# MoE gather depth, the DVE tail of the expert loop (register loads, eviction and own-row accumulation), and moving half of the second attention's normalisation to the Pool engine

A Trainium2 kernel in raw Bass, reviewed for correctness before it was run.

## The reference

~~~python
import numpy as np
import jax
import jax.numpy as jnp
def _softmax(x, axis=-1):
    return jax.nn.softmax(x, axis=axis)
def _gelu(x):
    return jax.nn.gelu(x, approximate=True)
def _silu(x):
    return jax.nn.silu(x)
def _sigmoid(x):
    return jax.nn.sigmoid(x)
def _layernorm(x, axis=-1, eps=1e-05):
    m = jnp.mean(x, axis=axis, keepdims=True)
    v = jnp.var(x, axis=axis, keepdims=True)
    return (x - m) / jnp.sqrt(v + eps)
def _scatter_add(tgt, idx, src, axis=0):
    return tgt.at[idx].add(src)
def _segment_sum(src, seg, n):
    return jax.ops.segment_sum(src, seg, n)
kernel_name = 'mk_hybrid_d1_jaxref_r8_30f164'
def setup_inputs(seed: int=0):
    np.random.seed(seed)
    _w = jnp.asarray
    def _L0_attn_a_setup():
        import jax, jax.numpy as jnp
        import numpy as np
        B, S, D = (4, 256, 128)
        key = jax.random.key(seed)
        k1, k2, k3, k4 = jax.random.split(key, 4)
        x = jax.random.normal(k1, (B, S, D), dtype=jnp.float32)
        Qw = jax.random.normal(k2, (D, D), dtype=jnp.float32) / 40
        Kw = jax.random.normal(k3, (D, D), dtype=jnp.float32) / 40
        Vw = jax.random.normal(k4, (D, D), dtype=jnp.float32) / 40
        return {'x': x, 'Qw': Qw, 'Kw': Kw, 'Vw': Vw}
    _L0_attn_a_in = _L0_attn_a_setup()
    def _L0_attn_b_setup():
        import jax, jax.numpy as jnp
        import numpy as np
        B, T, D = (2, 256, 128)
        H = 16
        HD = D // H
        DL = 64
        NR = 64
        EPS = 1.1920929e-07
        def _rms_norm(x, w):
            ms = jnp.mean(jnp.square(x), axis=-1, keepdims=True)
            return x * jax.lax.rsqrt(ms + EPS) * w
        key = jax.random.key(seed)
        ks = jax.random.split(key, 10)
        s = 0.02
        return {'x': jax.random.normal(ks[0], (B, T, D), dtype=jnp.float32), 'W_DQ': jax.random.normal(ks[1], (DL, HD), dtype=jnp.float32) * s, 'W_UQ': jax.random.normal(ks[2], (HD, DL), dtype=jnp.float32) * s, 'W_DKV': jax.random.normal(ks[3], (2 * DL, HD), dtype=jnp.float32) * s, 'W_UKV': jax.random.normal(ks[4], (2 * HD, 2 * DL), dtype=jnp.float32) * s, 'W_QR': jax.random.normal(ks[5], (NR, HD), dtype=jnp.float32) * s, 'W_KR': jax.random.normal(ks[6], (NR, HD), dtype=jnp.float32) * s, 'W_O': jax.random.normal(ks[7], (HD, HD), dtype=jnp.float32) * s, 'q_norm_w': jnp.ones((HD,), dtype=jnp.float32), 'k_norm_w': jnp.ones((HD,), dtype=jnp.float32)}
    _L0_attn_b_in = _L0_attn_b_setup()
    def _L0_ffn_setup():
        import jax, jax.numpy as jnp
        import numpy as np
        B, S, H, NH, E, F = (4, 128, 128, 16, 8, 512)
        D = H // NH
        EPS = 1e-05
        def _layernorm(x, g, b):
            mu = jnp.mean(x, axis=-1, keepdims=True)
            var = jnp.var(x, axis=-1, keepdims=True)
            return (x - mu) * jax.lax.rsqrt(var + EPS) * g + b
        key = jax.random.key(seed)
        ks = jax.random.split(key, 16)
        s = 0.02
        return {'x': jax.random.normal(ks[0], (B, S, H), jnp.float32), 'ln1_g': jnp.ones((H,), jnp.float32), 'ln1_b': jnp.zeros((H,), jnp.float32), 'ln2_g': jnp.ones((H,), jnp.float32), 'ln2_b': jnp.zeros((H,), jnp.float32), 'wq': jax.random.normal(ks[1], (H, H), jnp.float32) * s, 'bq': jnp.zeros((H,), jnp.float32), 'wk': jax.random.normal(ks[2], (H, H), jnp.float32) * s, 'bk': jnp.zeros((H,), jnp.float32), 'wv': jax.random.normal(ks[3], (H, H), jnp.float32) * s, 'bv': jnp.zeros((H,), jnp.float32), 'wo': jax.random.normal(ks[4], (H, H), jnp.float32) * s, 'bo': jnp.zeros((H,), jnp.float32), 'gate_w': jax.random.normal(ks[5], (H, E), jnp.float32) * s, 'gate_b': jnp.zeros((E,), jnp.float32), 'w1': jax.random.normal(ks[6], (E, H, F), jnp.float32) * s, 'b1': jnp.zeros((E, F), jnp.float32), 'w2': jax.random.normal(ks[7], (E, F, H), jnp.float32) * s, 'b2': jnp.zeros((E, H), jnp.float32)}
    _L0_ffn_in = _L0_ffn_setup()
    _d = {'L0_attn_a_x': _L0_attn_a_in['x'], 'L0_attn_a_Qw': _L0_attn_a_in['Qw'], 'L0_attn_a_Kw': _L0_attn_a_in['Kw'], 'L0_attn_a_Vw': _L0_attn_a_in['Vw'], 'L0_attn_b_W_DQ': _L0_attn_b_in['W_DQ'], 'L0_attn_b_W_UQ': _L0_attn_b_in['W_UQ'], 'L0_attn_b_W_DKV': _L0_attn_b_in['W_DKV'], 'L0_attn_b_W_UKV': _L0_attn_b_in['W_UKV'], 'L0_attn_b_W_QR': _L0_attn_b_in['W_QR'], 'L0_attn_b_W_KR': _L0_attn_b_in['W_KR'], 'L0_attn_b_W_O': _L0_attn_b_in['W_O'], 'L0_attn_b_q_norm_w': _L0_attn_b_in['q_norm_w'], 'L0_attn_b_k_norm_w': _L0_attn_b_in['k_norm_w'], 'L0_ffn_ln1_g': _L0_ffn_in['ln1_g'], 'L0_ffn_ln1_b': _L0_ffn_in['ln1_b'], 'L0_ffn_ln2_g': _L0_ffn_in['ln2_g'], 'L0_ffn_ln2_b': _L0_ffn_in['ln2_b'], 'L0_ffn_wq': _L0_ffn_in['wq'], 'L0_ffn_bq': _L0_ffn_in['bq'], 'L0_ffn_wk': _L0_ffn_in['wk'], 'L0_ffn_bk': _L0_ffn_in['bk'], 'L0_ffn_wv': _L0_ffn_in['wv'], 'L0_ffn_bv': _L0_ffn_in['bv'], 'L0_ffn_wo': _L0_ffn_in['wo'], 'L0_ffn_bo': _L0_ffn_in['bo'], 'L0_ffn_gate_w': _L0_ffn_in['gate_w'], 'L0_ffn_gate_b': _L0_ffn_in['gate_b'], 'L0_ffn_w1': _L0_ffn_in['w1'], 'L0_ffn_b1': _L0_ffn_in['b1'], 'L0_ffn_w2': _L0_ffn_in['w2'], 'L0_ffn_b2': _L0_ffn_in['b2']}
    _x0 = _d['L0_attn_a_x']
    _d['L0_attn_a_x'] = jax.random.normal(jax.random.fold_in(jax.random.key(seed), 1), (8, 256, 128), dtype=_x0.dtype)
    del _x0
    return _d
def reference(L0_attn_a_x, L0_attn_a_Qw, L0_attn_a_Kw, L0_attn_a_Vw, L0_attn_b_W_DQ, L0_attn_b_W_UQ, L0_attn_b_W_DKV, L0_attn_b_W_UKV, L0_attn_b_W_QR, L0_attn_b_W_KR, L0_attn_b_W_O, L0_attn_b_q_norm_w, L0_attn_b_k_norm_w, L0_ffn_ln1_g, L0_ffn_ln1_b, L0_ffn_ln2_g, L0_ffn_ln2_b, L0_ffn_wq, L0_ffn_bq, L0_ffn_wk, L0_ffn_bk, L0_ffn_wv, L0_ffn_bv, L0_ffn_wo, L0_ffn_bo, L0_ffn_gate_w, L0_ffn_gate_b, L0_ffn_w1, L0_ffn_b1, L0_ffn_w2, L0_ffn_b2):
    def _L0_attn_a_ref(x, Qw, Kw, Vw):
        import jax, jax.numpy as jnp
        import numpy as np
        B, S, D = (4, 256, 128)
        Q = x @ Qw
        K = x @ Kw
        V = x @ Vw
        d = x.shape[-1]
        S_len = x.shape[-2]
        mask = jnp.where(jnp.tril(jnp.ones((S_len, S_len), dtype=x.dtype)) == 0, -jnp.inf, 0.0).astype(x.dtype)
        scores = jnp.einsum('bqd,bkd->bqk', Q, K) / jnp.sqrt(jnp.asarray(d, x.dtype))
        scores = scores + mask
        attn = jax.nn.softmax(scores, axis=-1)
        return jnp.einsum('bqk,bkd->bqd', attn, V)
    def _L0_attn_b_ref(x, W_DQ, W_UQ, W_DKV, W_UKV, W_QR, W_KR, W_O, q_norm_w, k_norm_w):
        import jax, jax.numpy as jnp
        import numpy as np
        B, T, D = (2, 256, 128)
        H = 16
        HD = D // H
        DL = 64
        NR = 64
        EPS = 1.1920929e-07
        def _rms_norm(x, w):
            ms = jnp.mean(jnp.square(x), axis=-1, keepdims=True)
            return x * jax.lax.rsqrt(ms + EPS) * w
        b, t, d = x.shape
        scale = HD ** (-0.5)
        xh = x.reshape(b, t, H, HD).transpose(0, 2, 1, 3)
        c_q = jnp.einsum('bhtd,ld->bhtl', xh, W_DQ)
        q_c = jnp.einsum('bhtl,dl->bhtd', c_q, W_UQ)
        q_c_norm = _rms_norm(q_c, q_norm_w)
        q_r = jnp.einsum('bhtd,rd->bhtr', q_c_norm, W_QR)
        q = jnp.concatenate([q_c_norm, q_r], axis=-1)
        c_kv = jnp.einsum('bhtd,ld->bhtl', xh, W_DKV)
        kv = jnp.einsum('bhtl,dl->bhtd', c_kv, W_UKV)
        k_c, v_c = (kv[..., :HD], kv[..., HD:])
        k_c_norm = _rms_norm(k_c, k_norm_w)
        k_r = jnp.einsum('bhtd,rd->bhtr', xh, W_KR)
        k = jnp.concatenate([k_c_norm, k_r], axis=-1)
        scores = jnp.einsum('bhqd,bhkd->bhqk', q, k) * scale
        causal = jnp.triu(jnp.full((t, t), -jnp.inf, dtype=scores.dtype), k=1)
        attn = jax.nn.softmax(scores + causal, axis=-1)
        ctx = jnp.einsum('bhqk,bhkd->bhqd', attn, v_c)
        out = jnp.einsum('bhtd,od->bhto', ctx, W_O)
        return out.transpose(0, 2, 1, 3).reshape(b, t, d)
    def _L0_ffn_ref(x, ln1_g, ln1_b, ln2_g, ln2_b, wq, bq, wk, bk, wv, bv, wo, bo, gate_w, gate_b, w1, b1, w2, b2):
        import jax, jax.numpy as jnp
        import numpy as np
        B, S, H, NH, E, F = (4, 128, 128, 16, 8, 512)
        D = H // NH
        EPS = 1e-05
        def _layernorm(x, g, b):
            mu = jnp.mean(x, axis=-1, keepdims=True)
            var = jnp.var(x, axis=-1, keepdims=True)
            return (x - mu) * jax.lax.rsqrt(var + EPS) * g + b
        b, s, h = x.shape
        hn = _layernorm(x, ln1_g, ln1_b)
        q = (hn @ wq + bq).reshape(b, s, NH, D).transpose(0, 2, 1, 3)
        k = (hn @ wk + bk).reshape(b, s, NH, D).transpose(0, 2, 1, 3)
        v = (hn @ wv + bv).reshape(b, s, NH, D).transpose(0, 2, 1, 3)
        scores = jnp.einsum('bhqd,bhkd->bhqk', q, k) / jnp.sqrt(jnp.float32(D))
        attn = jax.nn.softmax(scores, axis=-1)
        o = jnp.einsum('bhqk,bhkd->bhqd', attn, v)
        o = o.transpose(0, 2, 1, 3).reshape(b, s, h)
        x = x + (o @ wo + bo)
        hn2 = _layernorm(x, ln2_g, ln2_b).reshape(-1, h)
        logits = hn2 @ gate_w + gate_b
        idx = jnp.argmax(logits, axis=-1)
        mid = jax.nn.relu(jnp.einsum('th,ehf->etf', hn2, w1) + b1[:, None, :])
        y = jnp.einsum('etf,efh->eth', mid, w2) + b2[:, None, :]
        moe = y[idx, jnp.arange(hn2.shape[0])]
        return x + moe.reshape(b, s, h)
    x = L0_attn_a_x
    x = x + _L0_attn_a_ref(_layernorm(x, axis=-1), L0_attn_a_Qw, L0_attn_a_Kw, L0_attn_a_Vw)
    x = x + _L0_ffn_ref(_layernorm(x, axis=-1), L0_ffn_ln1_g, L0_ffn_ln1_b, L0_ffn_ln2_g, L0_ffn_ln2_b, L0_ffn_wq, L0_ffn_bq, L0_ffn_wk, L0_ffn_bk, L0_ffn_wv, L0_ffn_bv, L0_ffn_wo, L0_ffn_bo, L0_ffn_gate_w, L0_ffn_gate_b, L0_ffn_w1, L0_ffn_b1, L0_ffn_w2, L0_ffn_b2)
    x = x + _L0_attn_b_ref(_layernorm(x, axis=-1), L0_attn_b_W_DQ, L0_attn_b_W_UQ, L0_attn_b_W_DKV, L0_attn_b_W_UKV, L0_attn_b_W_QR, L0_attn_b_W_KR, L0_attn_b_W_O, L0_attn_b_q_norm_w, L0_attn_b_k_norm_w)
    x = x + _L0_ffn_ref(_layernorm(x, axis=-1), L0_ffn_ln1_g, L0_ffn_ln1_b, L0_ffn_ln2_g, L0_ffn_ln2_b, L0_ffn_wq, L0_ffn_bq, L0_ffn_wk, L0_ffn_bk, L0_ffn_wv, L0_ffn_bv, L0_ffn_wo, L0_ffn_bo, L0_ffn_gate_w, L0_ffn_gate_b, L0_ffn_w1, L0_ffn_b1, L0_ffn_w2, L0_ffn_b2)
    return x
_drawn_inputs = setup_inputs
def setup_inputs(seed=0):
    import zlib
    import numpy as np
    out = dict(_drawn_inputs(seed))
    spreads = {'L0_attn_b_q_norm_w': (1.0, 0.6),
     'L0_attn_b_k_norm_w': (1.0, 0.6),
     'L0_ffn_ln1_g': (1.0, 0.6),
     'L0_ffn_ln1_b': (0.0, 0.8),
     'L0_ffn_ln2_g': (1.0, 0.2),
     'L0_ffn_ln2_b': (0.0, 0.1),
     'L0_ffn_bq': (0.0, 0.8),
     'L0_ffn_bk': (0.0, 0.8),
     'L0_ffn_bv': (0.0, 0.306),
     'L0_ffn_bo': (0.0, 0.1),
     'L0_ffn_gate_b': (0.0, 0.1),
     'L0_ffn_b1': (0.0, 0.315),
     'L0_ffn_b2': (0.0, 0.1)}
    factors = {'L0_attn_a_Qw': 8.0,
     'L0_attn_a_Kw': 8.0,
     'L0_attn_b_W_DQ': 8.0,
     'L0_attn_b_W_UQ': 8.0,
     'L0_attn_b_W_DKV': 8.0,
     'L0_attn_b_W_UKV': 8.0,
     'L0_attn_b_W_QR': 8.0,
     'L0_attn_b_W_KR': 8.0,
     'L0_attn_b_W_O': 8.0,
     'L0_ffn_wq': 8.0,
     'L0_ffn_wk': 8.0,
     'L0_ffn_wv': 4.876}
    for name, (base, spread) in spreads.items():
        noise = np.random.default_rng([zlib.crc32(name.encode()), seed]).standard_normal(out[name].shape)
        drawn = base * np.exp(spread * noise) if base else spread * noise
        out[name] = jnp.asarray(drawn.astype(out[name].dtype))
    for name, factor in factors.items():
        out[name] = (out[name] * factor).astype(out[name].dtype)
    return out
~~~

## The kernel before

This version passed the check below.

Parts that the change does not touch are left out, as marked.

~~~python
from contextlib import ExitStack
import concourse.bass as bass
from concourse import mybir
F32 = mybir.dt.float32
BF16 = mybir.dt.bfloat16
I32 = mybir.dt.int32
ALU = mybir.AluOpType
ACT = mybir.ActivationFunctionType
AX_X = mybir.AxisListType.X
P = 128
B, S = 8, 256
T = B * S
NT = T // P
CH = 512
NC = T // CH
H, DH = 16, 8
E, F = 8, 512
FC = F // P
NR = NT + E - 1
SHIFT = P - 2
NY = 2
E1 = E + 1
WARM = 16
DENSE = 12
SLOTS = 3
AHEAD = 8
SLOT = H * S
LN_EPS = 1e-5
RMS_EPS = 1.1920929e-07
NEG = -1e30
ONES16 = 0x3F803F80
HEAD_SCALE = DH ** -0.5
PB = P * S
QPARTS = 5
GC = 8 * DH + 8
def at_least(eng, sem, count):
    if isinstance(count, int) and count <= 0:
        return
    eng.wait_ge(sem, count)
def hybrid_block_kernel(nc, a, out):
    ctx = ExitStack()
    with ctx:
        ctx.enter_context(nc.allow_non_contiguous_dma("small weights are laid out on load"))
        def sb(name, shape, dt=F32):
            return ctx.enter_context(nc.sbuf_tensor(name, shape, dt))
        def sems(prefix, names):
            each = {n: ctx.enter_context(nc.semaphore(prefix + "_" + n)) for n in names.split()}
            return each
        q_parts = nc.dram_tensor("q_parts", (B, QPARTS, P * S), BF16, kind="Internal")
        k_parts = nc.dram_tensor("k_parts", (B, 3, P * S), BF16, kind="Internal")
        hat_rows = [nc.dram_tensor(f"hat_rows{i}", (T, 2 * P), F32, kind="Internal") for i in range(2)]
        moe_out = nc.dram_tensor("moe_out", (T, P), F32, kind="Internal")
        X = sb("X", [P, T])
        HAT = sb("HAT", [P, T])
        UV = sb("UV", [P, 2 * T])
        U, V = UV[:, 0:T], UV[:, T:2 * T]
        XT = sb("XT", [P, T])
        QP = sb("QP", [P, 3 * T], BF16)
        KP = sb("KP", [P, 3 * T], BF16)
        QS = sb("QS", [P, SLOTS * SLOT], BF16)
        KS = sb("KS", [P, SLOTS * SLOT], BF16)
        VP = sb("VP", [P, 2 * H * 32])
        PR = sb("PR", [P, 8 * CH])
        OT = sb("OT", [P, S])
        OTOK = sb("OTOK", [P, S])
        RC = sb("RC", [P, S])
        RES, RES2 = (sb(n, [P, 2 * CH]) for n in ("RES", "RES2"))
        MN = sb("MN", [P, 2 * 2 * 8])
        MHL = sb("MHL", [P, 2 * 2 * 16], BF16)
        MT = sb("MT", [16, 2 * S], BF16)
# ... lines 71 to 75 left out
        WN = RES[:, 0:2 * P]
        WQ, WK, WV, WO = (sb(n, [P, P]) for n in ("WQ", "WK", "WV", "WO"))
        GW = sb("GW", [P, E])
        GBR = sb("GBR", [P, E])
        BVR = sb("BVR", [P, P])
        BOR = sb("BOR", [P, P])
        COLS = sb("COLS", [P, 8])
        BQ, BK, G1, BE1, G2, BE2, QNW, KNW = (COLS[:, i:i + 1] for i in range(8))
        EPS = sb("EPS", [P, 3])
        TABLE = sb("TABLE", [P, 2])
        BDQK = sb("BDQK", [P, 2 * P])
        BDQ, BDK = BDQK[:, 0:P], BDQK[:, P:2 * P]
        BDG, BDV, BDO = (sb(n, [P, P]) for n in ("BDG", "BDV", "BDO"))
        SMALL = sb("SMALL", [P, 64])
        IDF = sb("IDF", [P, P])
        IDB = sb("IDB", [P, P], BF16)
        MSK = sb("MSK", [P, 2 * P], BF16)
        TRI = sb("TRI", [P, P], BF16)
        ONB = sb("ONB", [P, P], BF16)
        SELT = sb("SELT", [P, GC])
        BLK = sb("BLK", [P, P])
        BLKP = sb("BLKP", [P, P])
        BLKO = sb("BLKO", [P, P])
        REV = sb("REV", [P, E1])
        UPTO = sb("UPTO", [P, E * E])
        J128 = sb("J128", [P, NT])
        I24 = sb("I24", [P, NR])
        IOTA = sb("IOTA", [P, P])
        COL = sb("COL", [P, 1])
        ST = sb("ST", [P, NT * 6])
        tok = {n: sb("t_" + n, [P, NT]) for n in ("a", "b", "mean", "var", "std", "rstd", "c", "rt", "nm", "rs")}
        R = {n: RES[:, i * P:(i + 1) * P] for i, n in enumerate(("lg", "eq", "hw", "slot"))}
        HOTB = sb("HOTB", [P, NT * E], BF16)
        G9 = sb("G9", [P, NT * E1], BF16)
        CNT9 = sb("CNT9", [P, E1], BF16)
        RT_ = {n: sb("r_" + n, [P, E]) for n in ("u", "w", "c")}
        TOP = sb("TOP", [P, NT])
        SLSE = sb("SLSE", [P, NT + E1])
        SLOTI = sb("SLOTI", [P, NT + E1], I32)
        CMP = RC[:, 0:NR * (E - 1)]
        CMPU = RES[:, 4 * P:4 * P + NR * (E - 1)]
        EXF, TAF = (sb(n, [P, NR]) for n in ("EXF", "TAF"))
        EXI = sb("EXI", [P, NR], I32)
        TAU = sb("TAU", [P, NR], I32)
        HII = sb("HII", [P, NT + E1], I32)
        HIF, LOF = (sb(n, [P, NT + E1]) for n in ("HIF", "LOF"))
        KAP = sb("KAP", [P, NT])
        GIDS = sb("GIDS", [P, NT], I32)
        OWN = sb("OWN", [P, NR])
        bank = [ctx.enter_context(nc.psum_tensor(f"bank{i}", [P, CH], F32)) for i in range(8)]
        QT = PR[:, 4 * S:4 * S + T]
        KT = U
        PA = PR[:, 0:2 * S]
        PT = PR[:, 2 * S:4 * S]
        SQ, TOK = ([PR[:, o + i * CH:o + (i + 1) * CH] for i in range(n)] for o, n in ((0, 2), (2 * CH, 3)))
        MS, SD, INV = ([PR[:, 7 * CH + o + i * 64:7 * CH + o + (i + 1) * 64] for i in range(2)] for o in (0, P, 2 * P))
        KW, KK = PR[:, 5 * CH:6 * CH], PR[:, 6 * CH:7 * CH]
        TWS = PR[:, 0:7 * P]
        XST, YS, W1S, MIDT = ([PR[:, o + i * w:o + (i + 1) * w] for i in range(n)]
                              for o, w, n in ((0, P, 2), (2 * P, P, NY), ((NY + 2) * P, F, 2), ((NY + 10) * P, F, 2)))
        XROW = [UV[:, 2 * i * P:(2 * i + 2) * P] for i in range(NT)]
        XS, YROW = ([x[:, h * P:(h + 1) * P] for x in XROW] for h in range(2))
        XALL = HAT
        SLOT1 = QP[:, 0:NT * P]
        TILE1 = KP[:, 0:NT * 2 * NT]
        PAIR1 = KP[:, NT * 2 * NT:NT * 2 * NT + NT * NR]
        B1R = RES2[0:E * FC, 0:P]
        HITF = KP[:, NT * 2 * NT + NT * NR:NT * 3 * NT + NT * NR].rearrange("p (t i) -> p t i", i=NT)
        RAW = [RES[:, g * S:(g + 1) * S] for g in range(2)]
# ... lines 145 to 147 left out
        step = sems("step", "dve act")
        norm_names = "var std hat xt_ps xt "
        parts_names = " qa ka r2 q_done parts0 parts0b parts1 parts2 parts3"
        pa = sems("a", norm_names + "q_ps k_ps v_ps q_ev k_ev v_ev b1_ps scored maxed exped pt_ps pt o_ps done")
        core_names = ("qk_half qk_in0 qk_in1 qk_in2 scored maxed m_hi m_lo m_t m_out shift0 shift1 st exped kept pv v_padded raw0 raw1 selected "
                      "inverted normed turned o_t projected added")
        ffn_names = ("v_var v_std v_hat v_xt_ps v_xt logits hot below prefix experts taus "
                     "tile1 slot1 sums gids pair1 pair_sums x_t x_tb x_k w1 up mid relu down out y xu back0 back1 back2 back3")
        s_next = dict(var=pa["var"], std=pa["std"], std2=pa["q_ev"], rescaled=pa["k_ev"], hat=pa["hat"], xt_ps=pa["xt_ps"],
                      xt=pa["xt"], q_ps=pa["q_ps"], k_ps=pa["k_ps"], v_ps=pa["v_ps"], v_ev=pa["v_ev"], qa=pa["scored"],
                      ka=pa["maxed"], r2=pa["exped"], q_done=pa["pt_ps"], u0=pa["pt"], stored0=pa["o_ps"],
# ... lines 159 to 163 left out
        prep = sems("prep", "repeated product blocks")
        post_ln = dict(var=s_post["v_var"], std=s_post["v_std"], hat=s_post["v_hat"], xt_ps=s_post["v_xt_ps"],
                       xt=s_post["v_xt"])
        LAYERS = 2
        EARLY = 12
# ... lines 169 to 173 left out
        def phase_end(eng, own, k):
            eng.drain().then_inc(own, 1)
            for other in (ph["pe"], ph["act"], ph["dve"], ph["pool"], ph["sp"]):
                if other is not own:
                    eng.wait_ge(other, k)
        def phase_mark(eng, own):
# ... lines 180 to 212 left out
        def ln_scale(dve, s, lo, hi, k):
            dve.wait_ge(s["std"], k)
            dve_then(dve, dve.reciprocal(tok["rstd"][:, lo:hi], tok["std"][:, lo:hi]))
        def ln_hat(dve, s, src, twice, lo, hi):
            mean, scale = tok["mean"], tok["rt" if twice else "rstd"]
            for t in range(lo, hi):
                dve.tensor_scalar(hat_(t), tile_(src, t), mean[:, t:t + 1], scale[:, t:t + 1],
                                  ALU.subtract, ALU.mult).then_inc(s["hat"], 1)
        def ln_dve(dve, s, src, first=0):
            ln_variance(dve, s, src, first, 0, NT)
            ln_scale(dve, s, 0, NT, 1)
            ln_hat(dve, s, src, False, 0, NT)
        def ln_twice_dve(dve, s, src, first):
            ln_variance(dve, s, src, first, 0, NT)
            dve.wait_ge(s["std"], 1)
            dve_then(dve, dve.reciprocal(tok["rt"][:, :], tok["c"][:, :]))
            ln_hat(dve, s, src, True, 0, 4)
            dve.wait_ge(s["std2"], 1)
            dve_then(dve, dve.reciprocal(tok["rstd"][:, :], tok["std"][:, :]))
            dve.tensor_tensor(tok["c"][:, :], tok["c"][:, :], tok["rstd"][:, :], ALU.mult).then_inc(s["rescaled"], 1)
            ln_hat(dve, s, src, True, 4, NT)
        def deviation(act, s, lo, hi, k):
            act.wait_ge(s["var"], k)
# ... lines 236 to 251 left out
        def transpose_chunk(pe, s, c):
            pe.wait_ge(s["hat"], 4 * c + 4)
            for i in range(4):
                last = pe.transpose(bank[c][:, i * P:(i + 1) * P], hat_(4 * c + i), IDF[:, :])
# ... lines 256 to 260 left out
        def transpose_act(act, s, gain=None, bias=None, chunks=range(NC)):
            for c in chunks:
                act.wait_ge(s["xt_ps"], c + 1)
                dst = XT[:, c * CH:(c + 1) * CH]
                if gain is None:
                    act.activation(dst, bank[c][:, :], ACT.Copy).then_inc(s["xt"], 1)
                else:
                    act.activation(dst, bank[c][:, :], ACT.Identity, scale=gain, bias=bias).then_inc(s["xt"], 1)
        def attn_a_pe(pe):
            s = pa
            def turn(c):
                pe.wait_ge(s["hat"], 4 * c + 4)
                at_least(pe, s["v_ev"], c)
                for i in range(4):
# ... lines 275 to 371 left out
        def attn_a_dve(dve):
# ... lines 373 to 381 left out
            ln_scale(dve, s, 0, 4, 1)
            ln_hat(dve, s, X, False, 0, 4)
            dve.wait_ge(ld["x_rest"], 16)
            ln_variance(dve, s, X, 4, 4, NT)
            ln_scale(dve, s, 4, NT, 2)
            keys(0)
            ln_hat(dve, s, X, False, 4, 8)
            values(0)
            for step_ in range(NT + 2):
# ... lines 391 to 415 left out
        def next_pe(pe, s, core, b, n):
            if n == 4:
                c = next_chunk(b, 5)
                if c is not None:
                    at_least(pe, core["m_out"], 2 * b)
                    pe.wait_ge(s["xt"], c + 1)
                    pe.matmul(bank[5][:, :], WQ[:, :], XT[:, c * CH:(c + 1) * CH], start=True, stop=True)\
                        .then_inc(s["q_ps"], 1)
                c = next_chunk(b, 6)
                if c is not None:
                    at_least(pe, core["m_out"], 2 * b)
                    for i in range(4):
# ... lines 428 to 430 left out
            if n == 12:
                c = next_chunk(b, 4)
                if c is not None:
                    at_least(pe, core["m_out"], 2 * b + 1)
                    pe.wait_ge(s["hat"], 4 * c + 4)
                    for i in range(4):
                        last = pe.transpose(bank[5][:, i * P:(i + 1) * P], hat_(4 * c + i), IDF[:, :])
                    last.then_inc(s["xt_ps"], 1)
                c = next_chunk(b, 5)
                if c is not None:
                    at_least(pe, core["m_out"], 2 * b + 1)
                    pe.matmul(bank[5][:, :], WK[:, :], XT[:, c * CH:(c + 1) * CH], start=True, stop=True)\
                        .then_inc(s["k_ps"], 1)
        def next_out(pe, s, b, u):
            if u == 0:
                c = next_chunk(b, 5)
                if c is not None:
                    pe.wait_ge(s["r2"], 2 * c + 1)
                c = next_chunk(b, 6)
                if c is not None:
                    pe.wait_ge(s["v_ev"], c + 1)
            else:
                c = next_chunk(b, 4)
                if c is not None:
                    pe.wait_ge(s["xt"], c + 1)
                c = next_chunk(b, 5)
                if c is not None:
                    pe.wait_ge(s["r2"], 2 * c + 2)
        def next_rest(i):
            return halves(RES2[:, i * CH:(i + 1) * CH])
        def next_act(act, s, b, n):
# ... lines 462 to 468 left out
            if n == 6:
                c = next_chunk(b, 4)
                if c is not None:
                    lo, hi = 4 * c, 4 * c + 4
                    act.activation(TABLE[:, 0:1], EPS[:, 0:1], ACT.Sqrt)
# ... lines 474 to 479 left out
                c = next_chunk(b, 5)
                if c is not None:
                    if c == 0:
                        act.wait_ge(s_pre["parts0"], 48)
# ... lines 484 to 487 left out
                c = next_chunk(b, 6)
                if c is not None:
                    act.wait_ge(s["v_ps"], c + 1)
                    act.activation(V[:, c * CH:(c + 1) * CH], bank[5][:, :], ACT.Copy).then_inc(s["v_ev"], 1)
            if n == 10:
                c = next_chunk(b, 5)
                if c is not None:
                    second(c, 0)
            if n == 14:
                c = next_chunk(b, 4)
                if c is not None:
                    act.wait_ge(s["xt_ps"], c + 1)
                    act.activation(XT[:, c * CH:(c + 1) * CH], bank[5][:, :], ACT.Identity, scale=G1, bias=BE1)\
                        .then_inc(s["xt"], 1)
                c = next_chunk(b, 5)
                if c is not None:
                    first_part(c, 1)
            if n == 2:
                c = next_chunk(b, 6)
                if c is not None:
                    second(c, 1)
        def next_dve(dve, s, core, b, n):
# ... lines 510 to 520 left out
            c = next_chunk(b, 4)
            if c is not None:
                lo, hi = 4 * c, 4 * c + 4
                st = ST[:, 6 * lo:6 * hi].rearrange("p (t k) -> p t k", k=6)
# ... lines 525 to 554 left out
                if n == 10:
                    marks()
                    dve.tensor_tensor(c_, c_, rstd, ALU.mult).then_inc(s["rescaled"], 1)
                    ln_hat(dve, s, X, True, lo, lo + 2)
                if n == 11:
                    ln_hat(dve, s, X, True, lo + 2, hi)
            c = next_chunk(b, 5)
            if c is not None:
                if n == 7:
                    rest_of(c, 0)
                if n == 15:
                    rest_of(c, 1)
        def next_pool(pool, s, b, r):
# ... lines 568 to 573 left out
            c = next_chunk(b, 5)
            if c is not None and r == 2:
                third(c, 0)
            c = next_chunk(b, 6)
            if c is not None:
                if r == 0:
                    third(c, 1)
# ... lines 581 to 583 left out
            c = next_chunk(b, 7)
            if c is not None:
                if r == 0:
                    residual(4 * c + 3)
# ... lines 588 to 594 left out
        def core_pe(pe, s, merged):
# ... lines 596 to 600 left out
            def scores(b, n):
# ... lines 602 to 611 left out
                for qt in range(2):
                    last = pe.matmul(dst[:, qt * S:(qt + 1) * S], QS[0:SHIFT, bass.ds(slot_of(b) + n * S + qt * P, P)],
                                     KS[0:SHIFT, bass.ds(slot_of(b) + n * S, S)], start=True, stop=True)
                last.then_inc(s["scored"], 1)
            def causal_scores(b, g, j):
# ... lines 617 to 621 left out
                for i in range(n):
                    o = slot_of(b) + (first + i) * S
                    pe.matmul(bank[m % 2][:, i * w:(i + 1) * w], QS[0:SHIFT, bass.ds(o + qt * P, P)],
                              KS[0:SHIFT, bass.ds(o, w)], start=i == 0, stop=False)
                pe.matmul(dst[:, :, w - P:w], IDB[:, :],
                          MSK[:, 0:P].rearrange("p (o k) -> p o k", o=1).to_broadcast([P, n, P]),
                          start=False, stop=True).then_inc(s["scored"], 1)
            def shifted(b, n):
# ... lines 630 to 635 left out
                for kt in range(2):
                    lo = P if causal(b) and kt else 0
                    d = dst[:, kt * S:kt * S + S - lo]
                    last = pe.matmul(d, KS[:, bass.ds(slot_of(b) + n * S + kt * P, P)],
                                     QS[:, bass.ds(slot_of(b) + n * S + lo, S - lo)],
                                     start=True, stop=True)
# ... lines 642 to 798 left out
        def core_dve(dve, s, merged):
# ... lines 800 to 852 left out
            def batch(b, now, before, last_):
                for n in range(H):
# ... lines 855 to 866 left out
                    if n in (0, 13) and last_ and not before:
                        if n == 0:
                            ln_scale(dve, post_ln, 0, EARLY, 1)
                        lo, hi = ((0, 4), (4, EARLY))[n // 13]
                        ln_hat(dve, post_ln, U, False, lo, hi)
                    if n == 9 and last_:
                        invert(b - 2)
# ... lines 874 to 925 left out
        def core_sp(sp, s, parts, merged):
# ... lines 927 to 986 left out
            for b in range(SLOTS, batches):
                load(b)
                if merged:
                    c = next_chunk(b, B - 1)
                    if c is not None:
                        store_next(c)
        def rest(c, i):
# ... lines 994 to 1071 left out
        def inner_residual(pool, s):
            pool.wait_ge(s["rescaled"], 1)
            for t in range(NT):
                pool.wait_ge(s["hat"], t + 1)
                pool.tensor_scalar(tile_(U, t), hat_(t), tok["c"][:, t:t + 1], None, ALU.mult)\
                    .then_inc(s["u0"], 1)
# ... lines 1078 to 1081 left out
        def expert_reg(eng, i):
            return eng.value_load(EXI[0:1, i:i + 1], min_val=0, max_val=E - 1)
        def ffn_post_pe(pe, s, turn, first_layer):
            def logits(t):
# ... lines 1086 to 1113 left out
            def pair_sums():
                pe.wait_ge(s["pair1"], 1)
                for t in range(NT):
                    last = pe.matmul(bank[5][:, 0:NR], SLOT1[:, t * P:(t + 1) * P],
                                     PAIR1[:, t * NR:(t + 1) * NR], start=(t == 0), stop=(t == NT - 1))
                last.then_inc(s["pair_sums"], 1)
            pe.wait_ge(s["experts"], 1)
            if first_layer:
                pe.wait_ge(ld["moe"], 48)
            dense(pe, DENSE // 2, 7)
            for k in range(NR + 2):
                i = k
                if i < NT:
# ... lines 1127 to 1129 left out
                i = k - 1
                if 0 <= i < NR:
                    pe.wait_ge(s["x_k"], i + 1)
                    pe.wait_ge(s["w1"], i + 1)
# ... lines 1134 to 1140 left out
                i = k - 2
                if 0 <= i < NR:
                    e = expert_reg(pe, i)
                    pe.wait_ge(s["relu"], i + 1)
                    at_least(pe, s["out"], i - 1)
                    for c in range(FC):
                        last = pe.matmul(bank[6 + i % 2][:, 0:P], MIDT[i % 2][:, c * P:(c + 1) * P],
                                         W2[:, bass.ds(e * F + c * P, P)], start=(c == 0), stop=(c == FC - 1))
                    last.then_inc(s["down"], 1)
            pe.wait_ge(s["out"], NR)
            if first_layer:
                pe.wait_ge(s["back0"], 16)
        def ffn_post_act(act, s):
# ... lines 1154 to 1156 left out
            act.wait_ge(s["taus"], 1)
            for k in range(NR + 1):
                i = k
                if i < NT:
                    act.wait_ge(s["x_t"], i + 1)
                    act.activation(tile_(XALL, i), bank[i % 2][:, 0:P], ACT.Identity, scale=G2, bias=BE2)\
                        .then_inc(s["x_tb"], 1)
                if i < NR:
                    tau = act.value_load(TAU[0:1, i:i + 1], min_val=0, max_val=NT - 1)
                    act.wait_ge(s["x_tb"], min(i, NT - 1) + 1)
                    at_least(act, s["up"], i - 1)
                    act.activation(XST[i % 2], XALL[:, bass.ds(tau * P, P)], ACT.Copy).then_inc(s["x_k"], 1)
                i = k - 1
                if i >= 0:
                    act.wait_ge(s["mid"], i + 1)
                    act.activation(MIDT[i % 2], MIDT[i % 2], ACT.Relu).then_inc(s["relu"], 1)
        def ffn_post_dve(dve, s, turn, first_layer):
            ln_variance(dve, post_ln, U, EARLY, EARLY, NT)
            ln_scale(dve, post_ln, EARLY, NT, 2)
            ln_hat(dve, post_ln, U, False, EARLY, NT)
            whole_residual(dve, NC - 1)
            dve.wait_ge(s["logits"], 1)
            def te(buf):
                return buf.rearrange("p (t e) -> p t e", e=E)
            def over_t(row):
                return row.rearrange("p (o e) -> p o e", o=1).to_broadcast([P, NT, E])
            def over_e(col):
                return col.rearrange("p (t o) -> p t o", o=1).to_broadcast([P, NT, E])
# ... lines 1185 to 1231 left out
            def by_pair(x):
                return x.rearrange("p (k j) -> p k j", j=E - 1)
            def over_k(row):
                return row.rearrange("p (o j) -> p o j", o=1).to_broadcast([P, NR, E - 1])
            dve_then(dve, dve.tensor_tensor(RT_["c"][:, :], first, RT_["w"][:, :], ALU.add))
            dve_then(dve, dve.tensor_tensor(by_pair(CMP), over_k(RT_["c"][:, 1:E]),
                                            I24[:, :].rearrange("p (k o) -> p k o", o=1).to_broadcast([P, NR, E - 1]),
                                            ALU.is_le))
            dve.tensor_tensor(by_pair(CMPU), by_pair(CMP), over_k(RT_["u"][:, 1:E]), ALU.mult)
            dve_then(dve, dve.tensor_reduce(out=EXF[:, :], in_=by_pair(CMP), axis=AX_X, op=ALU.add))
            dve.tensor_copy(EXI[:, :], EXF[:, :]).then_inc(s["experts"], 1)
            dve_then(dve, dve.tensor_reduce(out=TAF[:, :], in_=by_pair(CMPU), axis=AX_X, op=ALU.add))
            dve_then(dve, dve.tensor_tensor(TAF[:, :], I24[:, :], TAF[:, :], ALU.subtract))
            dve.tensor_scalar(TAU[:, :], TAF[:, :], float(NT - 1), None, ALU.min).then_inc(s["taus"], 1)
            dve.wait_ge(s["experts"], 1)
            if first_layer:
                dve.wait_ge(ld["moe"], 48)
            expert = [expert_reg(dve, i) for i in range(2)]
            def first_weights(i):
                at_least(dve, s["up"], i - 1)
                dve.tensor_copy(W1S[i % 2], W1[:, bass.ds(expert[i] * F, F)]).then_inc(s["w1"], 1)
            first_weights(0)
            first_weights(1)
            dve_then(dve, dve.tensor_tensor(hw, hot, over_t(RT_["w"][:, :]), ALU.mult))
            dve_then(dve, dve.tensor_reduce(out=KAP[:, :], in_=hw, axis=AX_X, op=ALU.add))
            dve_then(dve, dve.tensor_tensor(KAP[:, :], KAP[:, :], HIF[:, 0:NT], ALU.add))
            dve.tensor_tensor(PAIR1.rearrange("p (t i) -> p t i", i=NR),
                              KAP[:, :].rearrange("p (t o) -> p t o", o=1).to_broadcast([P, NT, NR]),
                              I24[:, :].rearrange("p (o i) -> p o i", o=1).to_broadcast([P, NT, NR]),
                              ALU.is_equal).then_inc(s["pair1"], 1)
            def own_rows():
                dve.wait_ge(s["pair_sums"], 1)
                dve_then(dve, dve.tensor_copy(OWN[:, :], bank[5][:, 0:NR]))
            def evict(i):
                dve.wait_ge(s["down"], i + 1)
                dve.tensor_tensor(YS[i % NY], bank[6 + i % 2][:, 0:P], B2R[:, bass.ds(expert[i] * P, P)], ALU.add)\
                    .then_inc(s["out"], 1)
            def add_own(i):
                tau = dve.value_load(TAU[0:1, i:i + 1], min_val=0, max_val=NT - 1)
                dve.wait_ge(s["out"], i + 1)
                at_least(dve, s["y"], i)
                row = UV[:, bass.ds(tau * (2 * P) + P, P)]
                dve.scalar_tensor_tensor(out=row, in0=YS[i % NY], scalar=OWN[:, i:i + 1], in1=row,
                                         op0=ALU.mult, op1=ALU.add).then_inc(s["y"], 1)
            for k in range(1, NR + 2):
                i = k - 1
                if i < NR:
                    dve.wait_ge(s["up"], i + 1)
                    at_least(dve, s["down"], i - 1)
                    bias = B1C[:, bass.ds(expert[i] * FC, FC)].rearrange("p (c o) -> p c o", o=1)
                    dve.tensor_tensor(MIDT[i % 2].rearrange("p (c t) -> p c t", t=P),
                                      bank[2 + i % 2][:, :].rearrange("p (c t) -> p c t", t=P),
                                      bias.to_broadcast([P, FC, P]), ALU.add).then_inc(s["mid"], 1)
                i = k + 1
                if i < NR:
                    expert.append(expert_reg(dve, i))
                    first_weights(i)
                if k == 2:
                    own_rows()
                if k >= 3:
                    add_own(k - 3)
                if k >= 2:
                    evict(k - 2)
            add_own(NR - 1)
        def ffn_post_pool(pool, s, turn, hr, dst):
            pool.wait_ge(rows["stored"], 32 * NC * (turn + 1))
            pool.wait_ge(s["gids"], 1)
            for i in range(NT):
                at_least(pool, s["x_t"], i - AHEAD + 1)
                pool.indirect_dma_start(XROW[i], None, bass.AP(hr, 0, [[2 * P, T], [1, 2 * P]]),
                                        bass.IndirectOffsetOnAxis(GIDS[:, i:i + 1], 0)).then_inc(rows[f"in{i}"], 16)
            for i in range(NT):
                pool.wait_ge(s["y"], i + E)
                pool.indirect_dma_start(bass.AP(dst, 0, [[P, T], [1, P]]),
                                        bass.IndirectOffsetOnAxis(GIDS[:, i:i + 1], 0), YROW[i], None)\
                    .then_inc(rows["out"], 16)
        def ffn_post_sp(sp, s, turn, hr, last_layer):
            def store(src, half, c):
                sp.dma_start(bass.AP(hr, 2 * c * CH * P + half * P, [[2 * P, P], [2 * P * P, CH // P], [1, P]]),
                             src[:, c * CH:(c + 1) * CH].rearrange("p (t c) -> p t c", c=P)).then_inc(rows["stored"], 16)
            sp.wait_ge(s["xu"], EARLY // 4)
            for c in range(EARLY // 4):
                store(X, 1, c)
            for c in range(NC):
                sp.wait_ge(s["v_hat"], 4 * c + 4)
                store(HAT, 0, c)
            sp.wait_ge(s["xu"], NC)
            store(X, 1, NC - 1)
            sp.wait_ge(rows["stored"], 32 * NC * (turn + 1))
            sp.wait_ge(rows["out"], 16 * NT * (turn + 1))
            if not last_layer:
                for c in range(NC):
                    sp.dma_start(X[:, c * CH:(c + 1) * CH].rearrange("p (t c) -> p t c", c=P),
                                 bass.AP(moe_out, c * CH * P, [[P, P], [P * P, CH // P], [1, P]])).then_inc(s[f"back{c}"], 16)
        def b_small_pe(pe):
            pe.wait_ge(prep["repeated"], 1)
            pe.matmul(bank[7][:, 0:P], TWS[0:64, 0:P], TWS[0:64, P:2 * P], start=True, stop=True)
# ... lines 1329 to 1332 left out
        GROUPS = NT // 2
        QKB, VB, TB = (7, 0, 3), (1, 2), (4, 3, 2, 4)
        def b_pre_pe(pe, s):
            def x_turned(c):
                pe.wait_ge(s["hat"], 4 * c + 4)
                if c == NC - 1:
                    pe.wait_ge(s["r2"], 1)
# ... lines 1340 to 1487 left out
        def b_pre_dve(dve, s):
            def by_head(x):
                return x.rearrange("p (y n) -> p y n", n=H)
            def mean_square(g):
                dve.wait_ge(s["sq"], g + 1)
                at_least(dve, s["sd"], g - 1)
                dve.tensor_reduce(out=by_head(MS[g % 2]), in_=SQ[g % 2].rearrange("p (y d n) -> p y n d", d=DH, n=H),
                                  axis=AX_X, op=ALU.add).then_inc(s["ms"], 1)
            def scaled(g):
                dve.wait_ge(s["sd"], g + 1)
                dve_then(dve, dve.reciprocal(INV[g % 2], SD[g % 2]))
                at_least(dve, s["turned"], g - 2)
                inv = INV[g % 2].rearrange("p (y o n) -> p y o n", o=1, n=H).to_broadcast([P, 4, DH, H])
                dve.tensor_tensor(TOK[g % 3].rearrange("p (y d n) -> p y d n", d=DH, n=H),
                                  bank[QKB[g % 3]][:, :].rearrange("p (y d n) -> p y d n", d=DH, n=H), inv, ALU.mult)\
                    .then_inc(s["scaled"], 1)
            def statistics(c):
                for t in range(4 * c, 4 * c + 4):
                    last = stats(dve, X, t)
                return last
            dve.wait_ge(s_post["back0"], 16)
            dve_then(dve, statistics(0))
            ln_variance(dve, s, X, 4, 0, 4)
            ln_scale(dve, s, 0, 4, 1)
            ln_hat(dve, s, X, False, 0, 4)
            for c in range(1, NC):
                dve.wait_ge(s_post[f"back{c}"], 16)
                last = statistics(c)
            dve_then(dve, last)
            phase_mark(dve, ph["dve"])
            ln_variance(dve, s, X, NT, 4, NT)
            ln_scale(dve, s, 4, NT, 2)
            ln_hat(dve, s, X, False, 4, 8)
            mean_square(0)
            mean_square(1)
            scaled(0)
            ln_hat(dve, s, X, False, 8, 12)
            scaled(1)
            mean_square(2)
            ln_hat(dve, s, X, False, 12, NT)
            scaled(2)
            keys_sum(dve, s, 0)
            for step_ in range(3, GROUPS + 2):
                g = step_
                if g < GROUPS:
                    mean_square(g)
                g = step_ - 1
                if 3 <= g < GROUPS:
                    scaled(g)
                c = (step_ - 4) // 2
                if step_ % 2 == 0 and 0 < c < NC - 1:
                    keys_sum(dve, s, c)
        def keys_sum(dve, s, c):
            dve.wait_ge(s["g_ps"], c + 1)
            at_least(dve, s["qa"], 2 * c)
            at_least(dve, s["k_rest"], c)
            dve.wait_ge(s["kw"], c + 1)
            dve.tensor_tensor(KK, bank[6][:, :], KW, ALU.add).then_inc(s["kk"], 1)
            dve.wait_ge(s["qa"], 2 * c + 1)
            at_least(dve, s["q_done"], 2 * c - 3)
            dve.scalar_tensor_tensor(out=rest(c, 0), in0=halves(bank[4][:, :]), scalar=QNW,
                                     in1=part(QP, c, 0), op0=ALU.mult, op1=ALU.subtract).then_inc(s["r2"], 1)
        def b_pre_pool(pool, s):
            for c in range(NC):
                pool.wait_ge(s["qa"], 2 * c + 2)
                at_least(pool, s["q_done"], 2 * c - 2)
                pool.tensor_tensor(rest(c, 1), halves(KK), part(KP, c, 0), ALU.subtract).then_inc(s["k_rest"], 1)
                for i, buf in enumerate((QP, KP)):
                    pool.wait_ge(s["ka"], 2 * c + i + 1)
                    pool.tensor_tensor(part(buf, c, 2), rest(c, i), part(buf, c, 1),
                                       ALU.subtract).then_inc(s["q_done"], 1)
        def parts_of(p):
            return (p["parts0"], p["parts1"], p["parts2"], p["parts3"])
        block = ctx.enter_context(nc.Block())
        @block.sync
        def _(sp):
            for sem, t, n in ((ld["x"], 0, 4), (ld["x_rest"], 4, NT - 4)):
                sp.dma_start(tile_(X, t, n).rearrange("p (t c) -> p t c", c=P),
                             bass.AP(a["x"].tensor, t * P * P, [[P, P], [P * P, n], [1, P]])).then_inc(sem, 16)
            for n in ("Qw", "Kw", "Vw"):
                sp.dma_start(wa[n][:, :], a[n]).then_inc(ld["wa"], 16)
            def column(dst, name, dims, first=0):
                sp.dma_start(dst, bass.AP(a[name].tensor, first, dims)).then_inc(ld["small"], 16)
            def repeated(dst, name, n, sem):
                sp.dma_start(dst, bass.AP(a[name].tensor, 0, [[0, P], [1, n]])).then_inc(sem, 16)
            for dst, name in ((WN[:, 0:P], "wq"), (WN[:, P:2 * P], "wk"), (WV[:, :], "wv")):
                sp.dma_start(dst, a[name]).then_inc(ld["ffn"], 16)
            sp.dma_start(B1R, bass.AP(a["b1"].tensor, 0, [[P, E * FC], [1, P]])).then_inc(ld["b1"], 16)
            for g in range(2):
                sp.dma_start(WO[64 * g:64 * g + 64, :],
                             bass.AP(a["wo"].tensor, 16 * g * P, [[32 * P, 4], [P, 16], [1, P]])).then_inc(ld["ffn"], 16)
            sp.dma_start(GW[:, :], a["gate_w"]).then_inc(ld["ffn"], 16)
            repeated(GBR[:, :], "gate_b", E, ld["ffn"])
            repeated(BVR[:, :], "bv", P, ld["ffn"])
            repeated(BOR[:, :], "bo", P, ld["ffn"])
            for dst, name in ((G1, "ln1_g"), (BE1, "ln1_b"), (G2, "ln2_g"), (BE2, "ln2_b")):
                column(dst, name, [[1, P], [1, 1]])
# ... lines 1585 to 1619 left out
        def _(pool):
# ... lines 1621 to 1652 left out
            done(pool.iota(J128[:, :], [[P, NT]], base=0, channel_multiplier=0, allow_small_or_imprecise_dtypes=True))
            done(pool.iota(I24[:, :], [[1, NR]], base=0, channel_multiplier=0, allow_small_or_imprecise_dtypes=True))
            done(pool.iota(IOTA[:, :], [[1, P]], base=0, channel_multiplier=0, allow_small_or_imprecise_dtypes=True))
            done(pool.iota(COL[:, :], [[0, 1]], base=0, channel_multiplier=1, allow_small_or_imprecise_dtypes=True))
            pool.wait_ge(pa["hat"], 8)
            ln_hat(pool, pa, X, False, 8, NT)
            pool.wait_ge(pa["hat"], NT)
            done(pool.memset(KS[64:P, :].bitcast(I32), ONES16))
            done(pool.memset(QS[64:P, :].bitcast(I32), 0))
# ... lines 1662 to 1748 left out
_A, _B, _FF = "L0_attn_a_", "L0_attn_b_", "L0_ffn_"
_NAMES = {n: _A + n for n in ("x", "Qw", "Kw", "Vw")}
# ... lines 1751 to 1753 left out
def kernel(**inputs):
# ... lines 1755 to 1759 left out
    for short, name in _NAMES.items():
        arr = np.ascontiguousarray(inputs[name])
        arrays[f"in_{short}"] = arr
        args[short] = nc.dram_tensor(f"in_{short}", arr.shape, mybir.dt.from_np(arr.dtype), kind="ExternalInput").ap()
    out = nc.dram_tensor("out_x", (B, S, P), F32, kind="ExternalOutput").ap()
# ... lines 1765 to 1768 left out
~~~

## The change

The change shortens the DVE critical path in two phases. In the expert loop it loads the tile register before waiting on the down projection, evicts the newest product first, and then folds the previous product into its token rows; the last pair uses the static last tile, so it needs no register. Before the second attention, normalised tiles 8 to 15 are produced on Pool while DVE proceeds with the query and key statistics. The row gathers also run four tiles ahead instead of eight.

~~~diff
--- before.py
+++ after.py
@@ -22,9 +22,9 @@
 E1 = E + 1
 WARM = 16
 DENSE = 12
 SLOTS = 3
-AHEAD = 8
+AHEAD = 4
 SLOT = H * S
 LN_EPS = 1e-5
 RMS_EPS = 1.1920929e-07
 NEG = -1e30
@@ -1265,13 +1265,14 @@
             def evict(i):
                 dve.wait_ge(s["down"], i + 1)
                 dve.tensor_tensor(YS[i % NY], bank[6 + i % 2][:, 0:P], B2R[:, bass.ds(expert[i] * P, P)], ALU.add)\
                     .then_inc(s["out"], 1)
-            def add_own(i):
-                tau = dve.value_load(TAU[0:1, i:i + 1], min_val=0, max_val=NT - 1)
+            def tile_reg(i):
+                return dve.value_load(TAU[0:1, i:i + 1], min_val=0, max_val=NT - 1)
+            def add_own(i, tau):
                 dve.wait_ge(s["out"], i + 1)
                 at_least(dve, s["y"], i)
-                row = UV[:, bass.ds(tau * (2 * P) + P, P)]
+                row = YROW[NT - 1] if tau is None else UV[:, bass.ds(tau * (2 * P) + P, P)]
                 dve.scalar_tensor_tensor(out=row, in0=YS[i % NY], scalar=OWN[:, i:i + 1], in1=row,
                                          op0=ALU.mult, op1=ALU.add).then_inc(s["y"], 1)
             for k in range(1, NR + 2):
                 i = k - 1
@@ -1287,13 +1288,19 @@
                     expert.append(expert_reg(dve, i))
                     first_weights(i)
                 if k == 2:
                     own_rows()
-                if k >= 3:
-                    add_own(k - 3)
+                if 3 <= k <= NR:
+                    tau = tile_reg(k - 3)
+                if k == NR:
+                    next_tau = tile_reg(k - 2)
                 if k >= 2:
                     evict(k - 2)
-            add_own(NR - 1)
+                if 3 <= k <= NR:
+                    add_own(k - 3, tau)
+                if k == NR:
+                    add_own(k - 2, next_tau)
+            add_own(NR - 1, None)
         def ffn_post_pool(pool, s, turn, hr, dst):
             pool.wait_ge(rows["stored"], 32 * NC * (turn + 1))
             pool.wait_ge(s["gids"], 1)
             for i in range(NT):
@@ -1520,12 +1527,10 @@
             ln_hat(dve, s, X, False, 4, 8)
             mean_square(0)
             mean_square(1)
             scaled(0)
-            ln_hat(dve, s, X, False, 8, 12)
             scaled(1)
             mean_square(2)
-            ln_hat(dve, s, X, False, 12, NT)
             scaled(2)
             keys_sum(dve, s, 0)
             for step_ in range(3, GROUPS + 2):
                 g = step_
@@ -1547,8 +1552,10 @@
             at_least(dve, s["q_done"], 2 * c - 3)
             dve.scalar_tensor_tensor(out=rest(c, 0), in0=halves(bank[4][:, :]), scalar=QNW,
                                      in1=part(QP, c, 0), op0=ALU.mult, op1=ALU.subtract).then_inc(s["r2"], 1)
         def b_pre_pool(pool, s):
+            pool.wait_ge(s["hat"], 8)
+            ln_hat(pool, s, X, False, 8, NT)
             for c in range(NC):
                 pool.wait_ge(s["qa"], 2 * c + 2)
                 at_least(pool, s["q_done"], 2 * c - 2)
                 pool.tensor_tensor(rest(c, 1), halves(KK), part(KP, c, 0), ALU.subtract).then_inc(s["k_rest"], 1)
~~~

## The check

The check is the build for the chip, then a run in the instruction-level simulator with its race detector on. The run must end, and the outputs must be finite and agree with the reference within bounds. The ways it can end:

A. it passes
B. a data race: two accesses to the same memory (SBUF, PSUM or DRAM) that nothing orders, a PSUM bank conflict among them
C. a semaphore race: a wait that different increments can meet, or an increment or clear that is not ordered with a wait and can change what the wait sees
D. deadlock or hang: instructions wait on each other for ever, whether the build finds the cycle, the simulator stops, or the run times out
E. NaN or inf turns up in an output or on the way
F. wrong values: finite, but they differ from the reference by more than the check allows
G. a read of memory that was never written or still holds another tile's data, or an access out of bounds
H. the build refuses the kernel: no space, an operand or instruction that the hardware rules do not allow, or a check of the builder such as low-precision accumulation
I. the chip stops the program with an error

## The review, before the run

**Gather depth.** `at_least(pool, s["x_t"], i - AHEAD + 1)` now holds gather i until `x_t` reaches i-3. PE raises `x_t` for tile i-4 from its own gather, so the chain always moves. Gather 15 needs `x_t` = 12. Each gather keeps its own `in{i}` semaphore. Safe.

**Last pair without a register.** NR = 23. `TAU` is `I24` minus the sum of at most seven flags, each taken to be 0 or 1, clamped to 15. For index 22 that is at least 15, so it is exactly 15. `YROW[NT - 1]` starts at column 15·256+128, the same address the register form gave. Safe.

**Loop counts.** k runs from 1 to 24.
- `evict(k - 2)` covers 0..22.
- `add_own(k - 3, tau)` for k = 3..23 covers 0..20, k = 23 adds 21, and the call after the loop adds 22.
- `out` and `y` therefore both reach 23, and Pool's `y` wait of `i + E` tops out at 23.
- `add_own(21)` follows `evict(21)`, and `add_own(22)` follows `evict(22)`, so no wait precedes its producer.

**Registers.** `tau` and `next_tau` are separate loads, as the expert registers already were. One load per layer disappears.

**Hat on Pool.** DVE raises `hat` to 8 after `ln_scale(dve, s, 4, NT, 2)`. `pool.wait_ge(s["hat"], 8)` therefore covers `rstd`, `mean`, X and the old contents of HAT. Pool then supplies increments 9..16, and no two engines can meet the same wait. PE waits for `4 * c + 4` and depends on DVE for nothing that DVE now withholds. Later writers of X and of the statistics come after PE's wait for 16. The same `ln_hat(pool, ...)` form already runs in the first attention. Safe.

**YS, the place that deserves least trust.** NY = 2, so `evict(i)` overwrites the buffer that `add_own(i-2)` read.

Before the change, iteration k = i+2 ran `add_own(i-1)` first. Its `at_least(dve, s["y"], i)`, with argument i-1, waited for `y` ≥ i-1, so `add_own(i-2)` had completed before `evict(i)`.

Now `evict(i)` comes first. Take i = 4.
- `add_own(2)` is issued at the end of k = 5.
- At k = 6 DVE waits for `up` ≥ 6 and `down` ≥ 4, writes mid(5), copies the weights of pair 6 (`up` ≥ 5), loads a register, waits for `down` ≥ 5, and writes `YS[0]`.
- down(4) needs relu(4) and mid(4), and mid(4) was issued at k = 5 before `add_own(2)`. up(5) needs `x_k` and weights that were also issued earlier.
- No wait in the chain covers the completion of `add_own(2)`. The `y` wait for it comes only in `add_own(3)`, after the eviction.

What remains is DVE program order. The Trainium skill, in "VectorE: DVE Perf Modes", says the pipeline flush between DVE operations is no data-visibility fence; its measured cases are reads after writes. A write after a read is milder on silicon, and wrong values are unlikely here.

The detector is the question. The passing code orders this class of reuse even within one engine. `at_least(pool, s["q_done"], 2 * c - 2)` waits for Pool's own earlier read of the `rest` buffer. INV is double-buffered though DVE alone writes and reads it. In the old order YS would need only one buffer if program order were enough. That suggests a same-engine write after read needs a semaphore. Three YS buffers, or a `y` ≥ i-1 wait inside `evict`, would close the gap.

The tail is fine: `add_own(21)` waits for `y` ≥ 21 before `evict(22)` reuses `YS[0]`.

**Numerics.** The accumulation order and operands are unchanged.

Chances: A 35, B 55, C 2, D 2, E 1, F 2, G 1, H 2, I 0.

Forecast: B

## The result

The version failed with a data race.

~~~text
RaceCondition: Single-core race (core 0)
WRITE(PR) without proper synchronization with prior op READ(PR) which is DVE instruction #454, but this WRITE is only synchronized with DVE instructions through #451.
Prior Instruction I-5158 : DVE TensorScalarPtr out=[dt.float32@UV_set:R[DVE_tmp_5156][[4096, 128], [1, 128]]] in=[dt.float32@PR_set+256:[[4096, 128], [1, 128]], dt.float32@OWN_set:[[23, 128], [1, 1]], dt.float32@UV_set:R[DVE_tmp_5156][[4096, 128], [1, 128]]] op0=AluOpType.mult reverse0=False op1=AluOpType.add reverse1=False apply_transpose=False is_tensor_scalar_addr=False is_scalar_tensor_tensor=True is_tensor_tensor_scan=False negate_second_output=False  update:S[e_y]++1
Current Instruction I-5195 : DVE TensorTensor out=[dt.float32@PR_set+256:[[4096, 128], [1, 128]]] in=[dt.float32@bank6_set:[[512, 128], [1, 128]], dt.float32@B2R_set:R[DVE_tmp_5200][[1024, 128], [1, 128]]] op=AluOpType.add  update:S[e_out]++1
~~~

## The repair

A later version passed the same check. Against the failing version:

~~~diff
--- before.py
+++ after.py
@@ -12,19 +12,19 @@
 T = B * S
 NT = T // P
 CH = 512
 NC = T // CH
 H, DH = 16, 8
 E, F = 8, 512
 FC = F // P
 NR = NT + E - 1
 SHIFT = P - 2
-NY = 2
+NY = 3
 E1 = E + 1
 WARM = 16
 DENSE = 12
 SLOTS = 3
 AHEAD = 4
 SLOT = H * S
 LN_EPS = 1e-5
 RMS_EPS = 1.1920929e-07
 NEG = -1e30
~~~

## Why

The fault is the new order of eviction and accumulation over the two `YS` buffers. The old loop ran `add_own(k - 3)` and then `evict(k - 2)`. The new loop runs `evict(k - 2)` and then `add_own(k - 3, tau)`, with `NY = 2` unchanged.

The message identifies the pair. `PR_set+256` is column 2·P of `PR`, where `YS[0]` starts. The prior read takes `OWN_set` with no offset, which is `OWN[:, 0:1]`, so it is `add_own(0)`. The writer reads `bank6_set`, so its index is even. The next write of `YS[0]` after `evict(0)` is `evict(2)`.

In code order:

- At k = 3, DVE issues mid(2), `first_weights(4)`, `evict(1)` and `add_own(0)`.
- At k = 4, it issues mid(3), `first_weights(5)` and `evict(2)`.

If the tool numbers only these DVE instructions, and not the register loads, `add_own(0)` as #454 makes mid(2) #451. That is the point through which the write was said to be synchronized. `evict(2)` waits for `down` ≥ 3; down(2) needs relu(2), and relu(2) needs mid(2). Nothing in this chain reports the later #452, #453 or #454.

The read's own completion increment is `update:S[e_y]++1`. DVE waits for it in `at_least(dve, s["y"], i)` of `add_own(1)`, which is now issued after `evict(2)`. In the old order `add_own(1)` stood before `evict(2)`, so its wait for `y` ≥ 1 also covered the reuse of `YS[0]`. The reorder removed that ordering without replacing it.

The repair, `NY = 3`, restores it. `evict(i)` now overwrites the buffer that `add_own(i-3)` read. `add_own(i-2)`, issued one trip earlier, waits for `y` ≥ i-2, and that means `add_own(i-3)` has finished. The first reuse is `evict(3)` at k = 5, after `add_own(1)` at k = 4 waited for `y` ≥ 1. At the tail `evict(22)` reuses the buffer of `add_own(19)`, which is also covered. This is a real completion wait before each overwrite, so it cures the fault rather than hiding it from the checker.

`NY` also shifts `W1S` and `MIDT` by P columns. `MIDT[1]` now ends at column 2688 and shares 128 columns with `KW`, which starts at 2560; the repaired version passed the check with that layout.

`AHEAD = 4` is unchanged in the version that passed, and the diff shown leaves the Pool-side `ln_hat`, the early register loads and the static last tile as they were. They have nothing to do with the fault.

A `y` wait inside `evict` with `NY = 2` would also order the reuse; that was not run. The message does not say which layer the pair belongs to, and how the tool numbers instructions is inferred from the fit.

## On a chip

Harm on a chip is unlikely but not shown either way: this is a write after a read on one in-order engine, with mid(3) and `first_weights(5)` between the two. The Trainium skill's "VectorE: DVE Perf Modes" measures stale data only for same-engine reads after writes, and reports that one intervening DVE operation removes it; it measures no write after read between two operations. No run on a chip is shown.

## The review in hindsight

The review was right, in letter and in cause. The deciding step was to list what each wait before `evict` covers and to find that the `y` wait for the earlier reader "comes only in `add_own(3)`, after the eviction". It then used the passing code's own habits, such as the double-buffered `INV`, to judge that the checker does not accept program order alone on one engine.

Its example, `evict(4)` against `add_own(2)`, is the same pattern two trips after the reported `evict(2)` against `add_own(0)`. Its first proposed remedy, three `YS` buffers, is the repair that passed.

There is one small slip. At k = 6 the weights copied are those of pair 7, waiting for `up` ≥ 6, not "pair 6 (`up` ≥ 5)". up(5) still depends only on work issued before `add_own(2)`, so the conclusion stands.

## What to carry to other kernels

When two operations on one engine swap places around a rotating buffer, find the wait that ordered the old reuse and check that it is still issued before the new overwrite. Count the distance: moving the write ahead of the read's neighbour was repaired with one more buffer here, because the `y` wait already issued covers the accumulate before last. In this run the simulator's race detector did not take DVE program order as ordering for a write after a read, so name the semaphore that reports the reader's completion.
